# A change to a kernel

A Trainium2 kernel in raw Bass. Each change is traced through the code before it is run; then its result is given, and at the end why.

## The inputs

From the reference program:

~~~python
kernel_name = 'mk_gnn_preln_d2_gnn_r8_bb2b6b'
~~~

The reference program's inputs, by name, type and shape:

~~~text
x: float32 [6250, 128]
src: int32 [200000]
dst: int32 [200000]
edge_attr_64: float32 [200000, 64]
L0_gnn_W1: float32 [128, 64]
L0_gnn_b1: float32 [64]
L0_gnn_W2: float32 [64, 128]
L0_gnn_b2: float32 [128]
L1_gnn_We1: float32 [64, 128]
L1_gnn_be1: float32 [128]
L1_gnn_We2: float32 [128, 128]
L1_gnn_be2: float32 [128]
L1_gnn_Wlin: float32 [128, 128]
L1_gnn_Wn1: float32 [128, 128]
L1_gnn_bn1: float32 [128]
L1_gnn_Wn2: float32 [128, 128]
L1_gnn_bn2: float32 [128]
~~~

## The kernel

This version passes the check below. Parts that the changes do not touch are left out, as marked.

~~~python
import concourse.bass as bass
from concourse import mybir
from contextlib import ExitStack
fp32 = mybir.dt.float32
bf16 = mybir.dt.bfloat16
int32 = mybir.dt.int32
ALU = mybir.AluOpType
ACT = mybir.ActivationFunctionType
AX = mybir.AxisListType
P = 128
N_NODES, N_EDGES = 6250, 200000
F, HID, RBF = 128, 64, 64
NB = -(-N_NODES // P)
LAST_ROWS = N_NODES - (NB - 1) * P
W = 16
NW = NB * P // W
WB = P // W
WC = W * NB
CB = 7
CHUNKS = NB // CB
RB = 4
BATCHES = NB // RB
T = 2
Q = 4
U = Q * T
GE = P * U
G = -(-N_EDGES // GE)
RING = 4
ITERS = G // RING
HALVES = -(-G // P)
FULL1 = N_EDGES // GE - P
EVEN1 = FULL1 // 16 * 16
TAIL = N_EDGES - (P + FULL1) * GE
G1 = G - P
NC = G * U
UNITS = NC
UCOLS = -(-UNITS // P)
LAST_UNITS = UNITS - (UCOLS - 1) * P
FULL_TAIL = TAIL // P
HEAD = 2 * T
TESTS = 8
EXACT = 256
LOW = P // 2
HIGH = NB * P // LOW
PAD_DST = NB * P - 1
ASIDE = U - 1
PICKS = ITERS - 2
SP_ROWS = 72
ACT_ROWS = P - SP_ROWS
LAST_TILES = -(-TAIL // P)
PARTS = 3
TW = PARTS * HID
EPS = 1e-5
assert NB == CHUNKS * CB and NB == BATCHES * RB + 1 and G == ITERS * RING and 0 < FULL_TAIL < U and TAIL % P
assert NW <= 512 and WC // 2 <= 512 and UNITS % 2 == 0 and U == 8
assert N_NODES <= PAD_DST
assert SP_ROWS % RING == 0 and ACT_ROWS % RING == 0 and PICKS % 2 == 1
def gnn_kernel(nc, x, src, dst, edge_attr, W1, b1, W2, b2, We1, be1, We2, be2, Wlin, Wn1, bn1, Wn2, bn2, out):
    ctx = ExitStack()
    with ctx:
        def sb(name, shape, dt):
            return ctx.enter_context(nc.sbuf_tensor(name, shape, dt))
        def sem(name):
            return ctx.enter_context(nc.semaphore(name))
        gcn_table = [nc.dram_tensor(f"gcn_table{i}", (NB * P, TW), bf16, kind="Internal").ap() for i in range(2)]
        adjacency = nc.dram_tensor("adjacency", (NB, P, WB * WC), bf16, kind="Internal").ap()
        lin_table = nc.dram_tensor("lin_table", (NB * P, F), fp32, kind="Internal").ap()
        ident = sb("ident", [P, P], fp32)
        iota_f = sb("iota_f", [P, P], fp32)
        iota_u = sb("iota_u", [P, P, U], bf16)
        base_i = sb("base_i", [P, NB + 1], int32)
        neg_base = sb("neg_base", [P, NB + 1], fp32)
        eps_col = sb("eps_col", [P, 1], fp32)
        ones3 = sb("ones3", [PARTS, P], bf16)
        zeros_b = sb("zeros_b", [P, P], bf16)
        w1_sb = sb("w1_sb", [P, HID], fp32)
        w2_sb = sb("w2_sb", [HID, F], fp32)
        we1_sb = sb("we1_sb", [P, F], fp32)
        we2_sb = sb("we2_sb", [P, F], fp32)
        wlin_sb = sb("wlin_sb", [P, F], fp32)
        wn1_sb = sb("wn1_sb", [P, F], fp32)
        wn2_sb = sb("wn2_sb", [P, F], fp32)
        be1_col = sb("be1_col", [P, 1], fp32)
        bn1_col = sb("bn1_col", [P, 1], fp32)
        b1_all = sb("b1_all", [P, HID], fp32)
        b2_all = sb("b2_all", [P, F], fp32)
        bn2_all = sb("bn2_all", [P, F], fp32)
        be2_rows = sb("be2_rows", [PARTS, F], fp32)
        be2_hi = sb("be2_hi", [PARTS, F], bf16)
# ... lines 90 to 96 left out
        ACOLS = NB * P + P
        agg_t = agg[:, 0:ACOLS]
        tmsg = sb("tmsg", [P, NB, HID], fp32)
        table_sb = sb("table_sb", [P, NB, TW], bf16)
# ... lines 101 to 104 left out
        ADJ = 2 * WB * WC
# ... lines 106 to 108 left out
        shared3 = sb("shared3", [P, S3], fp32)
        def part(mem, at, n, dt=fp32):
            v = mem[:, at:at + n]
            return v if dt is fp32 else v.bitcast(dt)
        def halves(v):
            return v.rearrange("p (k e) -> p k e", k=HALVES)
        RAW = HALVES * GE
# ... lines 116 to 121 left out
        HOT = TESTS * NW // 2 + WC + P
# ... lines 123 to 130 left out
        KC = NC + 4
# ... lines 132 to 148 left out
        LATE = CHUNKS - 2
# ... lines 150 to 164 left out
        aside = [table_w[:, i * F:(i + 1) * F] for i in range(2)]
        sp_list = part(table_w, 2 * F, PICKS * SP_ROWS, int32)[0:1, :].rearrange("a (k r) -> a k r", r=SP_ROWS)
        act_list = part(tmsg_f, 0, PICKS * ACT_ROWS, int32)[0:1, :].rearrange("a (k r) -> a k r", r=ACT_ROWS)
        ea = part(shared2, RING * U * F, RING * U * RBF).rearrange("p (s c) -> p s c", s=RING)
        HIST_AT = ((pre, HOT), (shared2, CB * F + NC + (CHUNKS - LATE) * CB * F))
# ... lines 170 to 186 left out
        HC = T * WC // 2
        LO = P * T // 2
# ... lines 189 to 199 left out
        CHT = 3 * NC - CB * P
# ... lines 201 to 203 left out
        pa = ctx.enter_context(nc.psum_tensor("pa", [P, 2, 512], fp32))
        pb = ctx.enter_context(nc.psum_tensor("pb", [P, 2, 512], fp32))
        pc = ctx.enter_context(nc.psum_tensor("pc", [P, 512], fp32))
        pd = ctx.enter_context(nc.psum_tensor("pd", [P, 512], fp32))
        pe_iota = ctx.enter_context(nc.psum_tensor("pe_iota", [P, 512], fp32))
        pf = ctx.enter_context(nc.psum_tensor("pf", [P, 512], fp32))
# ... lines 210 to 265 left out
            def __init__(self, n):
                self.var = sem(f"{n}_var")
                self.std = sem(f"{n}_std")
                self.h = sem(f"{n}_h")
                self.turned = sem(f"{n}_turned")
                self.ht = sem(f"{n}_ht")
                self.mm = sem(f"{n}_mm")
                self.out = sem(f"{n}_out")
                self.stored = sem(f"{n}_stored")
        ln1, lin2, ln2 = Node("ln1"), Node("lin2"), Node("ln2")
        up, down = Node("up"), Node("down")
        tm_ready = sem("tm_ready")
        hi_ready = sem("hi_ready")
        rest_ready = sem("rest_ready")
        mid_ready = sem("mid_ready")
        split_ready = [sem(f"split_ready{i}") for i in range(2)]
        table_stored = [sem(f"table_stored{i}") for i in range(2)]
        out_stored = sem("out_stored")
        rows_free = sem("rows_free")
        class Pass:
            def __init__(self, n):
                self.idx_ready = sem(f"{n}_idx_ready")
                self.gathered = [sem(f"{n}_gathered{s}") for s in range(RING)]
                self.rows_used = sem(f"{n}_rows_used")
                self.hot = sem(f"{n}_hot")
                self.summed = sem(f"{n}_summed")
                self.added = sem(f"{n}_added")
        gcn = [Pass("gcn0"), Pass("gcn1")]
        lin = Pass("lin")
        next_hot = sem("next_hot")
        lists_in = sem("lists_in")
        sp_rows_in = [sem(f"sp_rows_in{i}") for i in range(2)]
        act_rows_in = [sem(f"act_rows_in{i}") for i in range(2)]
        base_in = sem("base_in")
        base_out = sem("base_out")
        ea_loaded = [sem(f"ea_loaded{s}") for s in range(RING)]
        ea_clean = sem("ea_clean")
        ea_turned = sem("ea_turned")
        ea_out = sem("ea_out")
        hid_mm = sem("hid_mm")
        hid_act = sem("hid_act")
        w_mm = sem("w_mm")
        msg_ready = sem("msg_ready")
        passed = sem("passed")
        shared_free = sem("shared_free")
        N_W = 17
        N_POOL = 13
        block = ctx.enter_context(nc.Block())
        TABLE_HALVES = [slice(0, (NB + 1) // 2), slice((NB + 1) // 2, NB)]
        def part_of(i):
            return slice(i * HID, (i + 1) * HID)
        def window_spans(eng, regs, b):
            eng.load(regs, windows[0:1, bass.ds(b, 1), :, :].rearrange("a b m w -> a (b m w)"))
        def odd_pair(eng, lead, start, first, end):
            eng.reg_alu(lead, end, first, ALU.subtract)
            eng.reg_add(lead, lead, 1)
            eng.reg_alu(lead, lead, T, ALU.bitwise_and)
            eng.reg_add(start, first, lead)
        def bank_rows(n, k, q):
            return row_banks[n][2 * k + q // 4][0:1, (q % 4) * P:(q % 4) * P + (G1 if k else P)]
        def fetch_rows(eng, regs, table, k, par, chunk, first, here, rows_in):
            eng.load(regs, table[:, bass.ds(k - 1, 1), chunk * here:(chunk + 1) * here].rearrange("a k r -> a (k r)"))
            for n in range(here):
                row = first + chunk * here + n
                eng.dma_start(aside[par][row:row + 1, :],
                              lin_table[bass.ds(eng.snap(regs[n], min_val=0, max_val=NB * P - 1), 1), :]).then_inc(rows_in[par], 16)
        def group_span(eng, regs, g):
            eng.load(regs, bounds[0:1, bass.ds(g * 2, 2)])
        def group_blocks(eng, regs, g):
            group_span(eng, regs, g)
            eng.reg_alu(regs[0], regs[0], 7, ALU.arith_shift_right)
            eng.reg_add(regs[1], regs[1], P - 1)
            eng.reg_alu(regs[1], regs[1], 7, ALU.arith_shift_right)
            return eng.snap(regs[0], min_val=0, max_val=NB - 1), eng.snap(regs[1], min_val=1, max_val=NB)
        @block.sync
        def _(sp):
            sp.wait_ge(raw_set, 2)
            for raw, arr in ((raw_d, dst), (raw_s, src)):
                sp.dma_start(raw[:, 0, :], arr[0:P * GE].rearrange("(p e) -> p e", e=GE)).then_inc(raw_loaded, 16)
                for first, end in ((0, EVEN1), (EVEN1, FULL1)):
                    sp.dma_start(raw[first:end, 1, :],
                                 arr[(P + first) * GE:(P + end) * GE].rearrange("(p e) -> p e", e=GE)).then_inc(raw_loaded, 16)
                sp.dma_start(raw[FULL1:FULL1 + 1, 1, 0:TAIL],
                             arr[(P + FULL1) * GE:N_EDGES].rearrange("(p e) -> p e", p=1)).then_inc(raw_loaded, 16)
            sp.wait_ge(raw_set, 3)
            sp.dma_start(xr[:, 0:NB - 1, :], x[0:(NB - 1) * P, :].rearrange("(b p) f -> p b f", p=P)).then_inc(x_loaded, 16)
            sp.dma_start(xr[0:LAST_ROWS, NB - 1, :], x[(NB - 1) * P:N_NODES, :]).then_inc(x_loaded, 16)
            def row(v, n):
                return v.rearrange("(a n) -> a n", a=1).to_broadcast([n, v.shape[0]])
            loads = [(w1_sb[:, :], W1), (w2_sb[:, :], W2), (we1_sb[0:RBF, :], We1), (we1_sb[RBF:2 * RBF, :], We1),
# ... lines 356 to 363 left out
            def store_adj(b, i):
                sp.wait_ge(win_out, (b + 1) * WB + 2)
                sp.dma_start(adjacency[bass.ds(b, 1), :, :].rearrange("a p c -> p (a c)"), adj[i]).then_inc(adj_stored[i], 16)
            store_adj(0, 0)
            with sp.Fori(0, NB // 2) as it:
# ... lines 369 to 373 left out
            def store_table(i):
                sp.wait_ge(split_ready[i], 2)
                sp.dma_start(gcn_table[i].rearrange("(b p) c -> p b c", p=P), table_sb[:, :, :]).then_inc(table_stored[i], 16)
# ... lines 377 to 379 left out
            with sp.Else():
                def load_adj(b, i):
                    sp.dma_start(adj[i], adjacency[bass.ds(b, 1), :, :].rearrange("a p c -> p (a c)")).then_inc(adj_loaded[i], 16)
                sp.wait_ge(adj_stored[0], 16 * (NB // 2 + 1) + 1)
                sp.wait_ge(adj_stored[1], 16 * (NB // 2) + 1)
                sp.wait_ge(sums_out[0], NB + 2)
                for i in range(4):
                    load_adj(i, i)
                with sp.Fori(1, BATCHES) as it:
                    for i in range(4):
                        sp.wait_ge(sums_ready[1], it * 4 + (i - 3))
                        load_adj(it * 4 + i, i)
                sp.wait_ge(sums_ready[1], NB - 4)
                load_adj(NB - 1, 0)
                sp.wait_ge(sums_ready[1], NB)
            def load_ea(g, s):
                rows = edge_attr[bass.ds(g * GE, GE), :].rearrange("(u p) f -> p u f", u=U)
                sp.dma_start(ea[:, s, :].rearrange("p (u f) -> p u f", u=U), rows).then_inc(ea_loaded[s], 16)
            sp.wait_ge(ea_clean, 1)
            for s in range(RING):
                load_ea(s, s)
            sp.wait_ge(ln2.stored, 16 * (BATCHES + 1))
            of_picks = src[RING * GE:(PICKS + 1) * RING * GE].rearrange("(a k e) -> a k e", a=1, e=RING * GE)
            picked = ((RING - 1) * U + ASIDE) * P
            sp.dma_start(sp_list, of_picks[:, :, picked:picked + SP_ROWS]).then_inc(lists_in, 16)
            sp.dma_start(act_list, of_picks[:, :, picked + SP_ROWS:picked + P]).then_inc(lists_in, 16)
            sp.wait_ge(lists_in, 32)
            row_at = [sp.alloc_register(f"row_at_sp{i}") for i in range(SP_ROWS // RING)]
            def load_turn(it, par=None):
                for s in range(RING):
                    sp.wait_ge(ea_turned, it * RING + (s - RING + 1))
                    load_ea(it * RING + s, s)
                    if par is not None:
                        fetch_rows(sp, row_at, sp_list, it - 1, par, s, 0, SP_ROWS // RING, sp_rows_in)
            load_turn(1)
            with sp.Fori(0, PICKS // 2) as i:
                load_turn(i * 2 + 2, 1)
                load_turn(i * 2 + 3, 0)
            for s in range(RING):
                g = (ITERS - 1) * RING + s
                sp.wait_ge(ea_turned, g - RING + 1)
                fetch_rows(sp, row_at, sp_list, PICKS, 1, s, 0, SP_ROWS // RING, sp_rows_in)
                if g < G - 1:
                    load_ea(g, s)
                else:
                    rest = g * GE + FULL_TAIL * P
                    sp.dma_start(ea[:, s, 0:FULL_TAIL * RBF].rearrange("p (u f) -> p u f", u=FULL_TAIL),
                                 edge_attr[g * GE:rest, :].rearrange("(u p) f -> p u f", u=FULL_TAIL)).then_inc(ea_loaded[s], 16)
                    sp.dma_start(ea[0:N_EDGES - rest, s, FULL_TAIL * RBF:(FULL_TAIL + 1) * RBF],
                                 edge_attr[rest:N_EDGES, :]).then_inc(ea_loaded[s], 16)
            for k in range(BATCHES):
                sp.wait_ge(down.out, k + 1)
                sp.dma_start(out[k * RB * P:(k + 1) * RB * P, :].rearrange("(b p) f -> p b f", p=P),
                             xr[:, k * RB:(k + 1) * RB, :]).then_inc(out_stored, 16)
            sp.wait_ge(down.out, BATCHES + 1)
            sp.dma_start(out[(NB - 1) * P:N_NODES, :], xr[0:LAST_ROWS, NB - 1, :]).then_inc(out_stored, 16)
            sp.wait_ge(out_stored, 16 * (BATCHES + 1))
        @block.gpsimd
        def _(pool):
            pool.memset(raw_d[:, 1, :], PAD_DST).then_inc(raw_set, 1)
            pool.iota(raw_s[:, 1, :], pattern=[[1, GE]], base=0, channel_multiplier=0).then_inc(raw_set, 1)
            pool.memset(xr[:, NB - 1, :], 0.0).then_inc(raw_set, 1)
            pool.iota(iota_i[:, :], pattern=[[1, P]], base=0, channel_multiplier=0).then_inc(pool_consts, 1)
# ... lines 443 to 455 left out
            pool.affine_select(out=ident[:, :], in_=ident[:, :], compare_op=ALU.not_equal, fill=1.0, base=0,
                               pattern=[[-1, P]], channel_multiplier=1).then_inc(pool_consts, 1)
            def gather(ps, table, dest, s, tiles=U):
                for j in range(tiles):
                    pool.indirect_dma_start(
                        out=dest(s, j), out_offset=None, in_=table,
                        in_offset=bass.IndirectOffsetOnAxis(ap=idx[:, s, j:j + 1], axis=0)).then_inc(ps.gathered[s], 16)
            def edge_pass(ps, table, dest, used, per):
                for s in range(RING):
                    pool.wait_ge(ps.idx_ready, s + 1)
                    gather(ps, table, dest, s)
                with pool.Fori(1, ITERS) as it:
                    for s in range(RING):
                        pool.wait_ge(ps.idx_ready, it * RING + (s + 1))
                        pool.wait_ge(used, (it * RING + (s - RING + 1)) * per)
                        pool.sem_inc(passed, 1)
                        gather(ps, table, dest, s)
# ... lines 473 to 481 left out
            with pool.Fori(0, BATCHES) as k:
                pool.wait_ge(ln2.out, k + 1)
                pool.sem_inc(passed, 1)
                pool.dma_start(rows[:, bass.ds(k * RB, RB), :], c1[:, 0:RB, :]).then_inc(ln2.stored, 16)
                pool.wait_ge(ln2.stored, k * 16 + 16)
                pool.sem_inc(rows_free, 1)
# ... lines 488 to 490 left out
            def linear_rows(s, j):
                return gat[:, s, j, :]
            def gather_turn(it, tiles):
                for s in range(RING):
                    pool.wait_ge(lin.idx_ready, it * RING + (s + 1))
                    pool.wait_ge(msg_ready, (it * RING + (s - RING + 1)) * 2)
                    pool.sem_inc(passed, 1)
                    gather(lin, lin_table, linear_rows, s, tiles if s == RING - 1 else U)
# ... lines 499 to 505 left out
        def _(act):
            mine = act.alloc_register("act_steps")
            act.reg_mov(mine, 0)
            def step(ins):
                ins.then_inc(act_done, 1)
                act.reg_add(mine, mine, 1)
                act.wait_ge(act_done, mine)
            act.wait_ge(raw_loaded, 16 * 8)
            act.wait_ge(turned, 4)
            act.activation(raw_f[:, :, :], raw_s[:, :, :], ACT.Copy).then_inc(raw_fp, 1)
            def transposes_out(nd, c, n):
                act.wait_ge(nd.turned, c + 1)
                act.activation(cht[0:n, :, :], pa_f[0:n, 0:CB * P].rearrange("p (b q) -> p b q", q=P),
                               ACT.Copy).then_inc(nd.ht, 1)
            act.wait_ge(pool_consts, N_POOL)
            act.wait_ge(x_loaded, 32)
            def row_sums(func, to, bias):
                for junk, first, end in ((unused[0], 0, LATE), (unused[1], LATE, CHUNKS)):
                    with act.Fori(first, end) as c:
                        for j in range(CB):
                            b = c * CB + j
                            last = act.activation(junk[:, bass.ds(b - first * CB, 1), :], xr[:, bass.ds(b, 1), :], func,
                                                  bias=bias(b), accum_out=to[:, bass.ds(b, 1)])
                        last.then_inc(ln1.var, 1)
# ... lines 530 to 533 left out
            act.wait_ge(ln1.var, 2 * CHUNKS)
            act.activation(std1[:, :], std1[:, :], ACT.Sqrt, bias=eps_col[:, :], scale=1.0 / F).then_inc(ln1.std, 1)
            with act.Fori(0, CHUNKS) as c:
                for j in range(CB):
# ... lines 538 to 542 left out
                act.activation(tmsg[:, bass.ds(c * CB, CB), :],
                               pb[:, 0, 0:CB * HID].rearrange("p (b q) -> p b q", q=HID), ACT.Copy).then_inc(ln1.out, 1)
            act.wait_ge(deg_ready, 1)
            act.activation(count_sb[:, LOW:2 * LOW], count_ps, ACT.Copy).then_inc(count_out, 1)
            act.wait_ge(deg_turned, 1)
            act.activation(deg_sb[:, :], deg_ps, ACT.Sqrt, bias=1.0).then_inc(deg_ready, 1)
            def split_parts(i):
                for h, blocks in enumerate(TABLE_HALVES):
                    act.wait_ge(tm_ready, 2 * i + h + 1)
                    act.activation(table_sb[:, blocks, part_of(0)], tmsg[:, blocks, :], ACT.Copy).then_inc(hi_ready, 1)
                for h, blocks in enumerate(TABLE_HALVES):
                    act.wait_ge(rest_ready, 2 * i + h + 1)
                    act.activation(table_sb[:, blocks, part_of(1)], agg_gcn[:, blocks, part_of(0)], ACT.Copy).then_inc(mid_ready, 1)
            split_parts(0)
            def next_idx(ps, g, s):
                act.activation(idx[:, s, :], idx_all[:, bass.ds(g * U, U)], ACT.Copy).then_inc(ps.idx_ready, 1)
            def first_idx(ps):
                for s in range(RING):
                    next_idx(ps, s, s)
            def after_gather(ps, it, s, less=0):
                act.wait_ge(ps.gathered[s], it * (16 * (U - less)) + 16 * U)
                next_idx(ps, (it + 1) * RING + s, s)
# ... lines 565 to 569 left out
            def sums_copy(i, b, bank):
                act.wait_ge(sums_ready[i], b + 1)
                act.activation(agg_gcn[:, bass.ds(b, 1), :].rearrange("p a c -> p (a c)"), bank[:, 0:TW],
                               ACT.Copy).then_inc(sums_out[i], 1)
            def build_block(b, i, k, stored, first=False):
                if not first:
                    act.wait_ge(adj_stored[i], stored + 1)
                for w in range(WB):
                    n = b * WB + w
                    act.wait_ge(head_used[1], n + 3)
                    act.activation(adj[i][:, w * WC:(w + 1) * WC].rearrange("p (h c) -> p h c", h=2),
                                   win_ps[w % 2][:, :, 0:WC // 2], ACT.Copy,
                                   accum_out=counts[:, bass.ds(n, 1)]).then_inc(win_out, 1)
                    if w == 1 and not first:
                        act.wait_ge(key_used[1 - i], k + 1)
                        act.sem_inc(passed, 1)
                        act.activation(keys[1 - i], keys[1 - i], ACT.Copy, bias=float(-2 * P * NB)).then_inc(key_ready[1 - i], 1)
                if not first:
                    sums_copy(0, b - 1, sums[1 - i])
            act.wait_ge(shared_free, 1)
            act.wait_ge(ln1.mm, CHUNKS)
            act.activation(keys[1], keys[0], ACT.Copy, bias=float(-P * NB)).then_inc(key_ready[1], 1)
            build_block(0, 0, 0, 0, first=True)
            with act.Fori(0, NB // 2) as it:
# ... lines 594 to 599 left out
            def gather_idx(i):
                first_idx(gcn[i])
                with act.Fori(0, ITERS - 1) as it:
                    for s in range(RING):
                        after_gather(gcn[i], it, s)
                for s in range(RING):
                    act.wait_ge(gcn[i].gathered[s], ITERS * 16 * U)
            def batch_turned(nd, i, k, n, rows):
                act.wait_ge(nd.turned, k + 1)
                act.activation(bt[i][0:rows, 0:n, :], pa[0:rows, i, 0:n * P].rearrange("p (b q) -> p b q", q=P),
                               ACT.Copy).then_inc(nd.ht, 1)
            def batch_std(k, n):
                act.wait_ge(ln2.var, k + 1)
                act.activation(st[:, 2, 0:n], st[:, 1, 0:n], ACT.Sqrt, bias=eps_col[:, :], scale=1.0 / F).then_inc(ln2.std, 1)
            def batch_out(k, n):
                act.wait_ge(ln2.mm, k + 1)
                act.wait_ge(rows_free, k + 1)
                act.activation(c1[:, 0:n, :], pb[:, 1, 0:n * F].rearrange("p (b q) -> p b q", q=F), ACT.Copy).then_inc(ln2.out, 1)
            def batch_steps(k, n):
                batch_turned(lin2, 0, k, n, HID)
                batch_std(k, n)
                batch_turned(ln2, 1, k, n, P)
                batch_out(k, n)
# ... lines 623 to 628 left out
            with act.Else():
                split_parts(1)
                act.wait_ge(split_ready[1], 2)
                def copies(i, last_batch=True, one_before=True):
                    sums_copy(1, i * RB, sums[0])
                    if one_before:
                        batch_out(i - 2, RB)
                    if last_batch:
                        batch_turned(lin2, 0, i - 1, RB, HID)
                    sums_copy(1, i * RB + 1, sums[1])
                    sums_copy(1, i * RB + 2, sums[0])
                    if last_batch:
                        batch_std(i - 1, RB)
                    sums_copy(1, i * RB + 3, sums[1])
                    if last_batch:
                        batch_turned(ln2, 1, i - 1, RB, P)
                copies(0, last_batch=False, one_before=False)
                copies(1, one_before=False)
                with act.Fori(2, BATCHES) as i:
                    copies(i)
                sums_copy(1, NB - 1, sums[0])
                batch_out(BATCHES - 2, RB)
                batch_steps(BATCHES - 1, RB)
            batch_steps(BATCHES, 1)
            def edge_act(g):
                act.wait_ge(ea_turned, g + 1)
                act.wait_ge(hid_mm, g * 2)
                act.activation(ea_t[:, :], pd[:, :], ACT.Copy).then_inc(ea_out, 1)
                for h in range(2):
                    act.wait_ge(hid_mm, g * 2 + (h + 1))
                    if not isinstance(g, int) or g > 0:
                        act.wait_ge(w_mm, g * 2 + (h - 1))
                    act.activation(act_t[:, h, :], pa[:, h, :], ACT.Silu, bias=be1_col[:, :]).then_inc(hid_act, 1)
            first_idx(lin)
            edge_act(0)
            act.wait_ge(lists_in, 32)
            act.wait_ge(ln2.stored, 16 * (BATCHES + 1))
            row_at = [act.alloc_register(f"row_at_act{i}") for i in range(ACT_ROWS // RING)]
            def act_turn(it, par=None):
                for s in range(RING):
                    edge_act(it * RING + (s + 1))
                    after_gather(lin, it, s, 1 if s == RING - 1 else 0)
                    if par is not None:
                        fetch_rows(act, row_at, act_list, it + 1, par, s, SP_ROWS, ACT_ROWS // RING, act_rows_in)
            act_turn(0, 1)
            with act.Fori(0, PICKS // 2) as i:
                act_turn(i * 2 + 1, 0)
                act_turn(i * 2 + 2, 1)
            act_turn(PICKS)
            for s in range(RING - 1):
                edge_act((ITERS - 1) * RING + s + 1)
            def mlp_silu(k, n):
                act.wait_ge(up.mm, k + 1)
                if k > 1:
                    act.wait_ge(down.mm, k - 1)
                act.activation(hid[k % 2][:, 0:n, :], pb[:, k % 2, 0:n * P].rearrange("p (b q) -> p b q", q=P), ACT.Silu,
                               bias=bn1_col[:, :]).then_inc(up.out, 1)
            for k in range(BATCHES + 1):
                mlp_silu(k, RB if k < BATCHES else 1)
        @block.vector
        def _(dve):
            mine = dve.alloc_register("dve_steps")
            dve.reg_mov(mine, 0)
            def step(ins):
                ins.then_inc(dve_done, 1)
                dve.reg_add(mine, mine, 1)
                dve.wait_ge(dve_done, mine)
            def bc(ap, n):
                return ap.rearrange("p (b a) -> p b a", a=1).to_broadcast([P, ap.shape[1], n])
            def numbers(n):
                return iota_t[:, 0:n, :].rearrange("p d (a t) -> p a d t", a=1).to_broadcast([P, Q, n, T])
            def pairs_of(t, g, n):
                return t[:, bass.ds(g * U, U)].rearrange("p (q a t) -> p q a t", a=1, t=T).to_broadcast([P, Q, n, T])
# ... lines 702 to 716 left out
            step(dve.tensor_copy(mm_f[:, :], mm_i[:, :]))
            dve.tensor_scalar(mm_f[:, HALVES:2 * HALVES], mm_f[:, HALVES:2 * HALVES], 1.0, None, ALU.add).then_inc(mm_ready, 1)
            dve.wait_ge(row_ready, 1)
            dve.tensor_copy(bounds[:, :].rearrange("a (g m) -> a m g", m=2), row_ps.rearrange("a (m g) -> a m g", m=2)).then_inc(bounds_ready, 1)
            def turned_copy(n, m, to):
                k, r = m // 2, m % 2
                gs = P if k == 0 else G1
                view = to[:, k * GE:k * GE + gs * U].rearrange("p (g j) -> p j g", j=U)[:, 4 * r:4 * r + 4, :]
                dve.wait_ge(turned, n + 1)
                dve.tensor_copy(view, banks[m].rearrange("p (j g) -> p j g", g=P)[:, :, 0:gs]).then_inc(turned_out, 1)
# ... lines 727 to 740 left out
            step(dve.memset(src_lo[:, NC:KC], 0.0))
            dve.scalar_tensor_tensor(keys[0][:, 0:NC], dst_f[:, :], float(NB), tmp_i, ALU.mult, ALU.add).then_inc(shared_free, 1)
            dve.sem_inc(key_ready[0], 1)
            dve.wait_ge(shared_free, 1)
# ... lines 745 to 756 left out
            for n in range(2):
# ... lines 758 to 762 left out
                for j in range(UCOLS):
# ... lines 764 to 767 left out
                    dve.tensor_scalar(tests[i % TESTS][0:rows, :], col_h[0:rows, 0:NW], unit_cols[0:rows, i:i + 1], None,
                                      ALU.is_ge if n else ALU.is_gt).then_inc(test_ready, 1)
            for n in range(2):
                dve.wait_ge(test_used, (n + 1) * UCOLS)
                of = span_ps[n].rearrange("a (b w) -> a b w", w=WB)
                to = windows[:, 0:NB, n, :]
                if n == 0:
                    dve.tensor_scalar(to, of, float(UNITS - HEAD), None, ALU.min).then_inc(windows_ready, 1)
                else:
                    dve.tensor_scalar(to, of, -float(HEAD), 0.0, ALU.add, ALU.max).then_inc(windows_ready, 1)
            dve.wait_ge(w_loaded, 16 * (N_W - 3))
            dve.wait_ge(pool_consts, N_POOL)
# ... lines 780 to 801 left out
            def split_rest(i):
                for h, blocks in enumerate(TABLE_HALVES):
                    dve.wait_ge(hi_ready, 2 * i + h + 1)
                    dve.tensor_tensor(agg_gcn[:, blocks, part_of(0)], tmsg[:, blocks, :], table_sb[:, blocks, part_of(0)],
                                      ALU.subtract).then_inc(rest_ready, 1)
                for h, blocks in enumerate(TABLE_HALVES):
                    dve.wait_ge(mid_ready, 2 * i + h + 1)
                    dve.tensor_tensor(table_sb[:, blocks, part_of(2)], agg_gcn[:, blocks, part_of(0)],
                                      table_sb[:, blocks, part_of(1)], ALU.subtract).then_inc(split_ready[i], 1)
                dve.wait_ge(split_ready[i], 2)
# ... lines 812 to 850 left out
            def columns(to, i, tile, ahead, w):
                return dve.tensor_scalar(to, col_h[:, :], keys[i][:, ahead:KC][:, bass.ds(tile, 1)], float(-WC * w),
                                         ALU.subtract, ALU.is_equal)
            def sources(to, iota, tile, ahead, n):
                return dve.tensor_tensor(to[:, :, :], iota[:, :, :],
                                         src_four[:, ahead:KC, 0:n][:, bass.ds(tile, 1), :].to_broadcast([P, P, n]),
                                         ALU.is_equal)
# ... lines 858 to 863 left out
                    def head_columns(j):
                        for t in range(T):
                            columns(head_col[w % 2][j][:, t, :], i, first_tile, j * T + t, w).then_inc(head_hot[j], 1)
# ... lines 867 to 875 left out
                    def loop_pair(e, u, ahead):
                        dve.reg_add(units[e], units[e], 1)
                        dve.wait_ge(tile_used[e][0], units[e])
                        columns(loop_col[e][:, 0, :], i, u, ahead, w)
                        dve.wait_ge(tile_used[e][1], units[e])
                        sources(loop_lo[e], iota_t, u, ahead, T).then_inc(tile_hot[e][0], 1)
                        columns(loop_col[e][:, 1, :], i, u, ahead + 1, w).then_inc(tile_hot[e][1], 1)
# ... lines 883 to 903 left out
            step(dve.tensor_reduce(over_f[:, :], pa[0:1, 0, 0:P], AX.X, ALU.max))
            dve.tensor_scalar(over_i[:, :], over_f[:, :], float(EXACT), None, ALU.is_ge).then_inc(over_ready, 1)
            dve.wait_ge(over_ready, 1)
            over = dve.alloc_register("over_dve")
# ... lines 908 to 914 left out
            def gcn_sum(first, n, to):
                blocks = bass.ds(first, n)
                a = agg_gcn[:, blocks, :]
                tm = tmsg[:, blocks, :]
                s0 = c0[:, 0:n, 0:HID]
                step(dve.tensor_tensor(s0, a[:, :, 0:HID], a[:, :, HID:2 * HID], ALU.add))
                step(dve.tensor_tensor(s0, s0, a[:, :, 2 * HID:3 * HID], ALU.add))
                step(dve.tensor_tensor(s0, s0, tm, ALU.add))
                return dve.tensor_tensor(to, s0, bc(dinv[:, blocks], HID), ALU.mult)
            def all_rows(ap, n):
                return ap.rearrange("p (a c) -> p a c", a=1).to_broadcast([P, n, ap.shape[1]])
# ... lines 926 to 977 left out
            dve.sem_inc(passed, 1)
            def messages(g, turns, s, par=None, before_it=None, rows_of=U):
                rows = gat[:, s, :, :].rearrange("p (i h) f -> p h i f", h=2)
                if s == RING - 1:
                    dve.wait_ge(lin.gathered[s], (turns - 1) * (16 * ASIDE) + (16 * U if rows_of == U else 16 * (1 + rows_of)))
                else:
                    dve.wait_ge(lin.gathered[s], turns * (16 * U))
                dve.sem_inc(passed, 1)
                if par is not None:
                    dve.wait_ge(sp_rows_in[par], before_it * (16 * SP_ROWS) + 16 * SP_ROWS)
                    dve.sem_inc(passed, 1)
                    dve.wait_ge(act_rows_in[par], before_it * (16 * ACT_ROWS) + 16 * ACT_ROWS)
                    dve.sem_inc(passed, 1)
                for h in range(2):
                    dve.wait_ge(w_mm, g * 2 + (h + 1))
                    if h == 1 and par is not None:
# ... lines 994 to 996 left out
                        dve.tensor_tensor(msgs[s % 2][:, h, own, :], pb[:, h, own * F:RING * F], aside[par], ALU.mult)\
                           .then_inc(msg_ready, 1)
                        continue
                    dve.tensor_tensor(msgs[s % 2][:, h, :, :], pb[:, h, :].rearrange("p (i f) -> p i f", f=F),
                                      rows[:, h, :, :], ALU.mult).then_inc(msg_ready, 1)
            def compare(to, offsets):
                return dve.tensor_tensor(to[:, :, :], iota_ps.rearrange("p (a d) -> p a d", a=1).to_broadcast([P, U, P]),
                                         bc(offsets, P), ALU.is_equal)
            hots = dve.alloc_register("hots_dve")
            dve.reg_mov(hots, 1)
            def one_hots(g, s):
                dve.wait_ge(next_hot, hots)
                dve.sem_inc(passed, 1)
                compare(hot_f[s % 2], dst_f[:, bass.ds(g * U, U)]).then_inc(lin.hot, 1)
            def add_sums(first, s):
                a = agg_t[:, bass.ds(first, P)]
                return dve.tensor_tensor(a, a, lin_sums[s % 2], ALU.add)
# ... lines 1014 to 1030 left out
            one_hots(0, 0)
            def message_turn(it, par=None, before_it=None):
                for s in range(1, RING + 1):
                    g = it * RING + s
                    group_span(dve, span, g - 1)
                    if s == RING - 1:
                        messages(g, it + 1, s, par, before_it)
                    else:
                        messages(g, it + (s // RING + 1), s % RING)
                    one_hots(g, s)
                    group_sums(g - 1, s - 1)
# ... lines 1042 to 1061 left out
        def _(pe):
# ... lines 1063 to 1105 left out
            def turn(nd, c, rows, n):
                pe.wait_ge(nd.h, c + 1)
                pe.sem_inc(passed, 1)
                for j in range(CB):
                    last = pe.transpose(pa_f[0:n, j * P:(j + 1) * P], rows(j), ident[:, :])
                last.then_inc(nd.turned, 1)
            pe.wait_ge(w_loaded, 16 * (N_W - 3))
            pe.wait_ge(windows_ready, 2)
            pe.sem_inc(hist_used, RING - 1)
            pe.matmul(count_ps, zeros_b[:, 0:HIGH], zeros_b[:, 0:LOW], start=True, stop=False).then_inc(hist_used, 1)
            HIST = ITERS // CHUNKS
            assert HIST * CHUNKS == ITERS
            wide = iota_t[:, :, :].rearrange("p d t -> p (d t)")[:, 0:P * T].rearrange("p (a c) -> p a c", a=1).to_broadcast([P, 2, P * T])
            def histogram(first, n):
                with pe.Fori(0, n) as i:
                    for s in range(RING):
                        pe.wait_ge(hist_hot, (first + i) * (2 * RING) + (2 * s + 2))
                        for u in range(U):
                            last = pe.matmul(count_ps, hist_hi[s][:, u // T, :, u % T], hist_lo[s][:, u // T, :, u % T], start=False, stop=False)
                        last.then_inc(hist_used, 1)
                        pe.matmul(pf[:, :], zeros_b[:, :], wide, start=True, stop=True)
            with pe.Fori(0, CHUNKS) as c:
# ... lines 1128 to 1133 left out
                histogram(c * HIST + HIST // 2, HIST - HIST // 2)
            pe.matmul(count_ps, zeros_b[:, 0:HIGH], zeros_b[:, 0:LOW], start=False, stop=True).then_inc(deg_ready, 1)
            pe.wait_ge(count_out, 1)
            every_other = ident[0:HIGH, 0:HIGH].rearrange("p (b h) -> p h b", h=2)
# ... lines 1138 to 1147 left out
            def convolve(i, b, block, bank, blocks=range(NB)):
                if blocks[0] == 0:
                    pe.wait_ge(sums_out[i], b + 1)
                    pe.sem_inc(passed, 1)
                by_source = block.rearrange("p (d h) -> p h d", h=NB)
                for h in blocks:
                    last = pe.matmul(bank[:, 0:TW], by_source[:, h, :], table_sb[:, h, :], start=(h == 0), stop=(h == NB - 1))
                if blocks[-1] == NB - 1:
                    last.then_inc(sums_ready[i], 1)
            def tile_counts(ps, lo, col, first=False, end=False):
                for h in range(2):
                    last = pe.matmul(ps[:, h, 0:WC // 2], lo, col[:, h * WC // 2:(h + 1) * WC // 2], start=first, stop=end)
                return last
            def head_counts(ps, n, w, j):
                for t in range(T):
                    pe.wait_ge(head_hot[j], n * T + (t + 1))
                    last = tile_counts(ps, head_lo[w % 2][:, :, j * T + t], head_col[w % 2][j][:, t, :],
                                       first=(j == 0 and t == 0), end=(j == 1 and t == T - 1))
                return last.then_inc(head_used[j], 1)
# ... lines 1167 to 1173 left out
                    def loop_pair(e):
                        pe.reg_add(units[e], units[e], 1)
                        for t in range(T):
                            pe.wait_ge(tile_hot[e][t], units[e])
                            tile_counts(ps, loop_lo[e][:, :, t], loop_col[e][:, t, :]).then_inc(tile_used[e][t], 1)
# ... lines 1179 to 1223 left out
            def batch_turn(nd, i, k, n, rows, to):
                pe.wait_ge(nd.h, k + 1)
                pe.sem_inc(passed, 1)
                for j in range(n):
                    last = pe.transpose(pa[0:to, i, j * P:(j + 1) * P], rows[:, j, :], ident[:, :])
                last.then_inc(nd.turned, 1)
            def batch_product(nd, i, k, n, rows, weights):
                pe.wait_ge(nd.ht, k + 1)
                for j in range(n):
                    last = pe.matmul(pb[:, i, j * F:(j + 1) * F], bt[i][0:rows, j, :], weights[:, :], start=True, stop=True)
                last.then_inc(nd.mm, 1)
            def sums_turn(k, n):
                batch_turn(lin2, 0, k, n, hch_in, HID)
            def sums_product(k, n):
                batch_product(lin2, 0, k, n, HID, w2_sb)
            def norm_turn(k, n):
                batch_turn(ln2, 1, k, n, hch, P)
            def norm_product(k, n):
                batch_product(ln2, 1, k, n, P, wlin_sb)
            def batch_steps(k, n):
                for stage in (sums_turn, sums_product, norm_turn, norm_product):
                    stage(k, n)
# ... lines 1246 to 1252 left out
                def convolve_batch(i, last_batch=True, one_before=True):
                    for j in range(RB):
                        pe.wait_ge(adj_loaded[j], i * 16 + 16)
                        convolve(1, i * RB + j, adj[j], sums[j % 2])
                        if j == 0 and one_before:
                            norm_product(i - 2, RB)
                        if j == 0 and last_batch:
                            sums_turn(i - 1, RB)
                        if j == 1 and last_batch:
                            sums_product(i - 1, RB)
                        if j == 3 and last_batch:
                            norm_turn(i - 1, RB)
# ... lines 1265 to 1273 left out
            def turn_ea(g, turns, s):
                pe.wait_ge(ea_loaded[s], turns * 16)
                pe.wait_ge(ea_out, g)
                for i in range(4):
                    last = pe.transpose(pd[:, i * P:(i + 1) * P], ea[:, s, i * P:(i + 1) * P], ident[:, :])
                last.then_inc(ea_turned, 1)
            def layer1(g):
                pe.wait_ge(ea_out, g + 1)
                for h in range(2):
                    half = slice(h * RBF, (h + 1) * RBF)
                    pe.matmul(pa[:, h, :], we1_sb[half, :], ea_t[half, :], start=True, stop=True).then_inc(hid_mm, 1)
            def layer2(g):
                for h in range(2):
                    if not isinstance(g, int) or g > 0:
                        pe.wait_ge(msg_ready, g * 2 + (h - 1))
                        pe.sem_inc(passed, 1)
                    pe.matmul(pb[:, h, :], ones3[:, :], be2_parts[:, :, :].rearrange("p i f -> p (i f)"),
                              start=True, stop=False)
                    pe.wait_ge(hid_act, g * 2 + (h + 1))
                    for i in range(4):
                        last = pe.matmul(pb[:, h, i * F:(i + 1) * F], act_t[:, h, i * P:(i + 1) * P], we2_sb[:, :],
                                         start=False, stop=(i == 3))
                    last.then_inc(w_mm, 1)
# ... lines 1297 to 1337 left out
            def mlp_up(k, n):
                if k > 1:
                    pe.wait_ge(up.out, k - 1)
                pe.matmul(pb[:, k % 2, 0:n * P], wn1_sb[:, :], agg_t[:, k * RB * P:(k * RB + n) * P],
                          start=True, stop=True).then_inc(up.mm, 1)
            def mlp_down(k, n):
                pe.wait_ge(up.out, k + 1)
                if k > 1:
                    pe.wait_ge(down.out, k - 1)
                for j in range(n):
                    last = pe.matmul(mlp_out[k % 2][:, j * F:(j + 1) * F], hid[k % 2][:, j, :], wn2_sb[:, :],
                                     start=True, stop=True)
                last.then_inc(down.mm, 1)
# ... lines 1351 to 1359 left out
_INS = ['x', 'src', 'dst', 'edge_attr_64', 'L0_gnn_W1', 'L0_gnn_b1', 'L0_gnn_W2', 'L0_gnn_b2', 'L1_gnn_We1', 'L1_gnn_be1',
        'L1_gnn_We2', 'L1_gnn_be2', 'L1_gnn_Wlin', 'L1_gnn_Wn1', 'L1_gnn_bn1', 'L1_gnn_Wn2', 'L1_gnn_bn2']
def kernel(**inputs):
# ... lines 1363 to 1368 left out
    for name in _INS:
        a = _np.ascontiguousarray(inputs[name])
        arrays[f"in_{name}_dram"] = a
        args.append(nc.dram_tensor(f"in_{name}_dram", a.shape, _mybir.dt.from_np(a.dtype), kind="ExternalInput").ap())
    args.append(nc.dram_tensor("out_dram", (N_NODES, F), _mybir.dt.float32, kind="ExternalOutput").ap())
# ... lines 1374 to 1377 left out
~~~

## The check

Each version is built for the chip and then run in the instruction-level simulator with its race detector on. The run must end, and the outputs must be finite and agree with the reference within bounds. A version can fail by a data race, a semaphore race, a deadlock, NaN or inf, wrong values, a read of memory that it has not written, or a refusal by the build. The simulator fills memory that was never written with NaN and refuses most reads of bytes that still belong to an earlier tile. The race detector takes semaphore waits and drains, with what follows from them, as order. Queue order serves between TensorE's matmuls and transposes, except in the row-tile case below; on another engine it does not order a compute instruction's write after an earlier compute instruction's read, whatever the distance. It also counts as data races, when nothing orders them, two engines on one PSUM bank and 32-partition quadrant, reads included; two matmuls from different row tiles of one tiling mode into one bank and quadrant; and two Pool instructions in which different Q7 cores both read or both write the same 16 partitions, the cores being counted from each operand's start partition. A wait on an engine's compute instruction covers its earlier compute instructions. Most reads of SBUF or PSUM bytes last written under another tensor's name are refused, padding included.

## Change 1, to the kernel above

~~~diff
--- before.py
+++ after.py
@@ -1,9 +1,11 @@
 import concourse.bass as bass
 from concourse import mybir
 from contextlib import ExitStack
+import itertools
 fp32 = mybir.dt.float32
 bf16 = mybir.dt.bfloat16
 int32 = mybir.dt.int32
+uint8 = mybir.dt.uint8
 ALU = mybir.AluOpType
 ACT = mybir.ActivationFunctionType
 AX = mybir.AxisListType
@@ -47,6 +49,7 @@
 PICKS = ITERS - 2
 SP_ROWS = 72
 ACT_ROWS = P - SP_ROWS
+ROW_BYTES = F * 4
 LAST_TILES = -(-TAIL // P)
 PARTS = 3
 TW = PARTS * HID
@@ -65,6 +68,7 @@
         gcn_table = [nc.dram_tensor(f"gcn_table{i}", (NB * P, TW), bf16, kind="Internal").ap() for i in range(2)]
         adjacency = nc.dram_tensor("adjacency", (NB, P, WB * WC), bf16, kind="Internal").ap()
         lin_table = nc.dram_tensor("lin_table", (NB * P, F), fp32, kind="Internal").ap()
+        lin_bytes = lin_table.rearrange("(a n) f -> a (n f)", a=1).bitcast(uint8)
         ident = sb("ident", [P, P], fp32)
         iota_f = sb("iota_f", [P, P], fp32)
         iota_u = sb("iota_u", [P, P, U], bf16)
@@ -294,6 +298,7 @@
         lin = Pass("lin")
         next_hot = sem("next_hot")
         lists_in = sem("lists_in")
+        lists_ready = sem("lists_ready")
         sp_rows_in = [sem(f"sp_rows_in{i}") for i in range(2)]
         act_rows_in = [sem(f"act_rows_in{i}") for i in range(2)]
         base_in = sem("base_in")
@@ -323,12 +328,17 @@
             eng.reg_add(start, first, lead)
         def bank_rows(n, k, q):
             return row_banks[n][2 * k + q // 4][0:1, (q % 4) * P:(q % 4) * P + (G1 if k else P)]
-        def fetch_rows(eng, regs, table, k, par, chunk, first, here, rows_in):
+        row_names = itertools.count()
+        def fetch_rows(eng, table, k, par, chunk, first, here, rows_in):
+            nth = next(row_names)
+            regs = [eng.alloc_register(f"row{nth}_{n}") for n in range(here)]
             eng.load(regs, table[:, bass.ds(k - 1, 1), chunk * here:(chunk + 1) * here].rearrange("a k r -> a (k r)"))
             for n in range(here):
                 row = first + chunk * here + n
-                eng.dma_start(aside[par][row:row + 1, :],
-                              lin_table[bass.ds(eng.snap(regs[n], min_val=0, max_val=NB * P - 1), 1), :]).then_inc(rows_in[par], 16)
+                at = eng.snap(regs[n], donate=True, min_val=0, max_val=(NB * P - 1) * ROW_BYTES)
+                eng.dma_start(aside[par][row:row + 1, :].bitcast(uint8), lin_bytes[:, bass.ds(at, ROW_BYTES)]).then_inc(rows_in[par], 16)
+            for reg in regs:
+                eng.free_register(reg)
         def group_span(eng, regs, g):
             eng.load(regs, bounds[0:1, bass.ds(g * 2, 2)])
         def group_blocks(eng, regs, g):
@@ -403,14 +413,13 @@
             picked = ((RING - 1) * U + ASIDE) * P
             sp.dma_start(sp_list, of_picks[:, :, picked:picked + SP_ROWS]).then_inc(lists_in, 16)
             sp.dma_start(act_list, of_picks[:, :, picked + SP_ROWS:picked + P]).then_inc(lists_in, 16)
-            sp.wait_ge(lists_in, 32)
-            row_at = [sp.alloc_register(f"row_at_sp{i}") for i in range(SP_ROWS // RING)]
+            sp.wait_ge(lists_ready, 2)
             def load_turn(it, par=None):
                 for s in range(RING):
                     sp.wait_ge(ea_turned, it * RING + (s - RING + 1))
                     load_ea(it * RING + s, s)
                     if par is not None:
-                        fetch_rows(sp, row_at, sp_list, it - 1, par, s, 0, SP_ROWS // RING, sp_rows_in)
+                        fetch_rows(sp, sp_list, it - 1, par, s, 0, SP_ROWS // RING, sp_rows_in)
             load_turn(1)
             with sp.Fori(0, PICKS // 2) as i:
                 load_turn(i * 2 + 2, 1)
@@ -418,7 +427,7 @@
             for s in range(RING):
                 g = (ITERS - 1) * RING + s
                 sp.wait_ge(ea_turned, g - RING + 1)
-                fetch_rows(sp, row_at, sp_list, PICKS, 1, s, 0, SP_ROWS // RING, sp_rows_in)
+                fetch_rows(sp, sp_list, PICKS, 1, s, 0, SP_ROWS // RING, sp_rows_in)
                 if g < G - 1:
                     load_ea(g, s)
                 else:
@@ -650,10 +659,12 @@
                 batch_out(BATCHES - 2, RB)
                 batch_steps(BATCHES - 1, RB)
             batch_steps(BATCHES, 1)
-            def edge_act(g):
+            def edge_act(g, rows=None):
                 act.wait_ge(ea_turned, g + 1)
                 act.wait_ge(hid_mm, g * 2)
                 act.activation(ea_t[:, :], pd[:, :], ACT.Copy).then_inc(ea_out, 1)
+                if rows is not None:
+                    fetch_rows(act, act_list, rows[0], rows[1], rows[2], SP_ROWS, ACT_ROWS // RING, act_rows_in)
                 for h in range(2):
                     act.wait_ge(hid_mm, g * 2 + (h + 1))
                     if not isinstance(g, int) or g > 0:
@@ -662,14 +673,14 @@
             first_idx(lin)
             edge_act(0)
             act.wait_ge(lists_in, 32)
+            act.activation(act_list, act_list, ACT.Copy, scale=float(ROW_BYTES)).then_inc(lists_ready, 1)
+            act.activation(sp_list, sp_list, ACT.Copy, scale=float(ROW_BYTES)).then_inc(lists_ready, 1)
+            act.wait_ge(lists_ready, 2)
             act.wait_ge(ln2.stored, 16 * (BATCHES + 1))
-            row_at = [act.alloc_register(f"row_at_act{i}") for i in range(ACT_ROWS // RING)]
             def act_turn(it, par=None):
                 for s in range(RING):
-                    edge_act(it * RING + (s + 1))
+                    edge_act(it * RING + (s + 1), None if par is None else (it + 1, par, s))
                     after_gather(lin, it, s, 1 if s == RING - 1 else 0)
-                    if par is not None:
-                        fetch_rows(act, row_at, act_list, it + 1, par, s, SP_ROWS, ACT_ROWS // RING, act_rows_in)
             act_turn(0, 1)
             with act.Fori(0, PICKS // 2) as i:
                 act_turn(i * 2 + 1, 0)
~~~

### Trace

1. The diff, in order.
 - `itertools`, `uint8` and `ROW_BYTES = 512` are added.
 - `lin_bytes` is a flat byte view of `lin_table`.
 - A semaphore `lists_ready` is added.
 - `fetch_rows` allocates and frees its own registers, takes the list value as a byte offset (`donate=True`), and copies 512 bytes into `aside[par]`.
 - SP waits on `lists_ready` 2 in place of `lists_in` 32; its two fetch call sites change.
 - `edge_act` gains `rows` and fetches right after the `ea_t` copy.
 - ACT scales both lists in place by 512.
 - `act_turn` fetches inside `edge_act`, no longer after it and `after_gather`.

2. Constants. GE = 128·8 = 1024, G = 196, ITERS = 49, PICKS = 47. SP reads 72/4 = 18 values per call and ACT 56/4 = 14. List lengths are 47·72 = 3384 and 47·56 = 2632 int32 on partition 0.

3. Is the scaled index exact? ScalarE computes in fp32. The largest source is 6249, and 6249·512 = 3,199,488, below 2^24; a power-of-two scale is exact. The declared maximum is 6271·512 = 3,210,752, and adding 512 gives 3,211,264 = 6272·512, the table's whole size. The last row therefore fits.

4. Is the byte copy the same row? `lin_table` has F = 128 fp32 per row, 512 bytes. The destination is `aside[par][row:row+1, :]` viewed as uint8, also 512 bytes on one partition. Both sides are uint8, so no cast DMA arises on SP or ACT.

5. Are the lists written before scaling, and scaled before loading? SP's two DMAs give `lists_in` 32, and ACT waits for 32 before both activations. These raise `lists_ready` to 2; SP and ACT both wait for 2 before any `eng.load`. The activations use disjoint storage, `tmsg_f` and `table_w`, and each element is overwritten at its own place. No other increment of `lists_ready` exists. That order holds.

6. Does ACT read `lin_table` too early? `act.wait_ge(ln2.stored, 16 * (BATCHES + 1))` still stands before `act_turn(0, 1)`. SP has the same wait before its list DMAs. Both are covered.

7. Registers: names are unique through `row_names`, and each call takes 14 or 18. What `donate=True` followed by `free_register` does in the builder is not something the Trainium skill says; no verdict is placed on it.

8. Which waits did the ACT fetch lose? Formerly, at (it, s), it followed all of `edge_act(4it+s+1)` and `after_gather(lin, it, s)`. It now follows only `ea_turned >= g+1`, `hid_mm >= 2g`, and earlier calls. Lost from ahead of it are both `hid_mm` half waits, both `w_mm` waits and the gather wait.

9. Who last read that `aside` buffer? `act_turn(it)` fetches k = it+1. Lists start at group 4, so k serves group 4k+3. The buffer alternates by k, so the previous reader is k-2 = it-1, group 4(it-1)+3 = 4it-1, at h = 1: `dve.tensor_tensor(... aside[par], ALU.mult).then_inc(msg_ready, 1)`. That raises `msg_ready` to 8it.

10. Did the old order cover this reader? In `edge_act(4it+1)`, h = 1 waits `w_mm >= 8it+2`, the end of layer2(4it) h = 1. That matmul follows `pe.wait_ge(msg_ready, g * 2 + (h - 1))` = 8it. Hence the old fetch at s = 0 came after the DVE read. The old gather wait at s = 0 only reaches message group 4it-4, but `w_mm` was a covering link.

11. First trips now. For it = 0, k = 1 has no earlier list reader; for it = 1, k = 2, buffer 0, likewise. For it = 2, k = 3, buffer 1: the previous reader is group 7, needing `msg_ready` 16. The new fetch at s = 0 sits in `edge_act(9)` after `ea_turned >= 10` and `hid_mm >= 18`. Earlier, `edge_act(8)` h = 1 waited `w_mm >= 16`, the end of layer2(7), whose message wait was 14, covering group 6. `after_gather(lin, 1, 3)` waits for the rows group 7 needs, which precede its messages.

12. Could `ea_turned` 10 or `hid_mm` 18 carry the read? The first is turn_ea(9), which itself waits `ea_loaded` and `ea_out >= 9`. The second is layer1(8), waiting `ea_out >= 9`. Neither waits on `msg_ready`. A wait on a PE instruction covers earlier PE ones, so turn_ea(9) would help only if issued after layer2(8) or a summing matmul of group 7. The PE loop's order is left out. Layer1(8) must precede layer2(8), since layer2 needs `hid_act`. ACT's own `w_mm` wait in `edge_act` before overwriting `act_t` would be redundant if turn_ea(g) followed layer2(g-1), so the printed waits point to turn_ea(9) ahead of layer2(8).

13. What of the sums of group 7 on PE? Layer2(8) has its own wait for group 7's messages, and DVE runs `messages(g)`, `one_hots`, then `group_sums(g-1)`. Both fit sums of group 7 after layer2(8). No printed path remains from the DVE read of group 7 to the write.

14. Middle and last trips. At it = 24, s = 0, the reader is group 95 (`msg_ready` 192); earlier ACT waits cover 190 only. At it = 46, k = 47, the reader is group 183, with the same gap. For s = 1, `edge_act(4it+1)` has already waited `w_mm` 8it+2, so s = 1 to 3 are ordered; only s = 0, rows 72 to 85, is exposed.

15. Does SP share the gap? SP fetches k at `ea_turned >= 4k+1`, turn_ea(4k), while its previous reader is group 4k-5. turn_ea(4k) waits `ea_out >= 4k`, thus ACT after edge_act(4k-2), whose `w_mm` wait reaches layer2(4k-3) and message group 4k-4. SP is covered.

16. The semaphore side: early fetches also raise `act_rows_in[par]` without order against DVE's wait for k-2, so a `>=` wait could be met by later increments. This follows from the same lost link. The DMA's write to `aside` precedes its increment, so the memory conflict is likely reported first.

17. Forecast: the arithmetic and list handoff hold; the moved ACT fetch at s = 0, first at it = 2, most likely writes `aside[1]` rows 72 to 85 unordered with DVE's multiply of group 7. The remaining doubt is the unseen PE order.

Verdict before the run: it fails with a data race (chance of passing: 27 in 100).

### Result

The version failed with a data race.

~~~text
RaceCondition: Single-core race (core 0)
WRITE(table_sb) without proper synchronization with prior op WRITE(table_sb) that updates act_rows_in1 to 16, but this WRITE only waited on act_rows_in1 >= 0. Both are SDMA packets (numbered per (queue, engine) ring, over the whole run, in the order their producers registered them): prior is packets on HWDGE queue of Activation (qActDynamicHW) engines 0 (#0 on engine 0); current is packets on HWDGE queue of Activation (qActDynamicHW) engines 0 (#112 on engine 0): same ring (engine 0), but no packet from #0 up to (not including) #112 carries DMB or WB, and a bit on the later packet itself order [cut]
Prior Instruction I-2749 : ACT DMACopy out=[dt.uint8@table_sb_set+1355264:[[18816, 1], [1, 512]], R64[Activation_bcreg0_lo:Activation_bcreg0_hi]] in=[dt.uint8@lin_table_set:R[Activation_row12_0][[512, 1], [1, 512]], R64[Activation_bcreg0_lo:Activation_bcreg0_hi]] queue=qActDynamicHW mode=Copy oob_is_err=True cce_op=AluOpType.bypass single_packet=False ant_dge_precooked=True  update:S[act_rows_in1]+=16
Current Instruction I-3084 : ACT DMACopy out=[dt.uint8@table_sb_set+1355264:[[18816, 1], [1, 512]], R64[Activation_bcreg0_lo:Activation_bcreg0_hi]] in=[dt.uint8@lin_table_set:R[Activation_row20_0][[512, 1], [1, 512]], R64[Activation_bcreg0_lo:Activation_bcreg0_hi]] queue=qActDynamicHW mode=Copy oob_is_err=True cce_op=AluOpType.bypass single_packet=False ant_dge_precooked=True  update:S[act_rows_in1]+=16
~~~

## Trying a fix

Steps 9 to 13 found it: I-2749 is the k = 1 write, I-3084 the k = 3 write at `s = 0`, packets #0 and #112 after 2·56 rows, into `aside[1]`. The message is cut. A repair must restore `w_mm >= 8it+2` before the fetch; half 1 already waits for it.

~~~diff
--- before.py
+++ after.py
@@ -664,10 +664,10 @@
                 act.wait_ge(hid_mm, g * 2)
                 act.activation(ea_t[:, :], pd[:, :], ACT.Copy).then_inc(ea_out, 1)
-                if rows is not None:
-                    fetch_rows(act, act_list, rows[0], rows[1], rows[2], SP_ROWS, ACT_ROWS // RING, act_rows_in)
                 for h in range(2):
                     act.wait_ge(hid_mm, g * 2 + (h + 1))
                     if not isinstance(g, int) or g > 0:
                         act.wait_ge(w_mm, g * 2 + (h - 1))
+                    if h == 1 and rows is not None:
+                        fetch_rows(act, act_list, rows[0], rows[1], rows[2], SP_ROWS, ACT_ROWS // RING, act_rows_in)
                     act.activation(act_t[:, h, :], pa[:, h, :], ACT.Silu, bias=be1_col[:, :]).then_inc(hid_act, 1)
             first_idx(lin)
~~~

The `w_mm` wait of half 1 reaches layer2(4it), which waited for `msg_ready` 8it, so DVE has counted and read the old rows before they and `act_rows_in` are written again. The fetch still precedes the second Silu and the gather wait. It waits for nothing itself beyond loads, so a deadlock is unlikely. A later fault in the byte offsets or registers, hidden so far, is the remaining risk. Chance of passing: 87 in 100.

The patched version passed the check.

The pass confirms that fetching behind half 1's `w_mm` wait orders the reuse of `aside`; it was not run on a chip. The patch cures the fault and keeps the fetch ahead of the gather wait, but gives up its place before the first Silu and the half waits, at `s = 1` to 3 too, which were already ordered. "A repair must restore `w_mm >= 8it+2`" is too strong: a direct wait for `msg_ready` 8it gives the same order.

## Why change 1 failed

The rule is that a reused buffer needs a semaphore path from its last access on another engine to the next write. The Trainium skill's page "DMA: Bandwidth & Descriptors" says that one queue does not order a DMA's write after an earlier DMA's write. Before the change, the half loop of `edge_act`, with its `w_mm` waits, stood ahead of ACT's fetch. On a chip, row data could be replaced before DVE reads it; not run.

The trace in hindsight. The forecast was right. Steps 8 to 11 decided it and hold. The message names the two DMA writes, while the trace named the write against DVE's read; the same missing wait causes both.

Step 12 guessed the left-out PE order, and the result bears out that no path ran through it. Step 7's register doubt is settled for the build and simulator. The increment hazard in step 16 comes from the same gap, and the patched version closes it by fetching after half 1's `w_mm` wait.

To carry over. When a DMA into a two-slot buffer is moved earlier within a turn, list the waits it jumped over and recount whether any remaining wait reaches the slot's last reader, especially for the turn's first chunk.
